# A change to a kernel

A Trainium2 kernel in raw Bass. Each change is traced through the code before it is run; then its result is given, and at the end why.

## The reference

~~~python
import numpy as np
import jax
import jax.numpy as jnp
def _softmax(x, axis=-1):
    return jax.nn.softmax(x, axis=axis)
def _gelu(x):
    return jax.nn.gelu(x, approximate=True)
def _silu(x):
    return jax.nn.silu(x)
def _sigmoid(x):
    return jax.nn.sigmoid(x)
def _layernorm(x, axis=-1, eps=1e-05):
    m = jnp.mean(x, axis=axis, keepdims=True)
    v = jnp.var(x, axis=axis, keepdims=True)
    return (x - m) / jnp.sqrt(v + eps)
def _scatter_add(tgt, idx, src, axis=0):
    return tgt.at[idx].add(src)
def _segment_sum(src, seg, n):
    return jax.ops.segment_sum(src, seg, n)
kernel_name = 'mk_adj_preln_d1_adj_r2_455312'
def setup_inputs(seed: int=0):
    np.random.seed(seed)
    _w = jnp.asarray
    def _rec_inputs():
        import jax
        import jax.numpy as jnp
        _gk = jax.random.key(seed)
        x = -0.0005207 + 1.001 * jax.random.normal(jax.random.fold_in(_gk, 1), (8192, 128), jnp.float32)
        _a = jax.random.bernoulli(jax.random.fold_in(_gk, 2), 0.000976562, (8192, 8192))
        _a = jnp.logical_or(_a, jnp.eye(8192, dtype=bool))
        _af = _a.astype(jnp.float32)
        _af = _af * jax.random.uniform(jax.random.fold_in(_gk, 3), (8192, 8192), jnp.float32, 0.05, 1)
        adj = _af
        return (x, adj)
    x, adj = _rec_inputs()
    def _L0_gnn_setup():
        import jax, jax.numpy as jnp
        import numpy as np
        ALPHA = 0.1
        N, F = (8192, 128)
        key = jax.random.key(seed)
        k1, k2, k3 = jax.random.split(key, 3)
        x = jax.random.normal(k1, (N, F), dtype=jnp.float32)
        adj = jax.random.uniform(k2, (N, N), dtype=jnp.float32)
        h = jax.random.normal(k3, (N, F), dtype=jnp.float32)
        return {'x': x, 'adj': adj, 'h': h}
    _L0_gnn_all = _L0_gnn_setup()
    _L0_gnn_in = {k: v for k, v in _L0_gnn_all.items() if k in ('h',)}
    del _L0_gnn_all
    return {'x': x, 'adj': adj, 'L0_gnn_h': _L0_gnn_in['h']}
def reference(x, adj, L0_gnn_h):
    import jax
    import jax.numpy as jnp
    def _L0_gnn_ref(x, adj, h):
        import jax, jax.numpy as jnp
        import numpy as np
        ALPHA = 0.1
        N, F = (8192, 128)
        return (1.0 - ALPHA) * (adj @ x) + ALPHA * h
    h = jnp.maximum(_layernorm(x, axis=-1), 0.0)
    x = x + _L0_gnn_ref(h, adj, L0_gnn_h)
    return x
_drawn_inputs = setup_inputs
def setup_inputs(seed=0):
    import zlib
    import numpy as np
    out = dict(_drawn_inputs(seed))
    spreads = {}
    factors = {}
    for name, (base, spread) in spreads.items():
        noise = np.random.default_rng([zlib.crc32(name.encode()), seed]).standard_normal(out[name].shape)
        drawn = base * np.exp(spread * noise) if base else spread * noise
        out[name] = jnp.asarray(drawn.astype(out[name].dtype))
    for name, factor in factors.items():
        out[name] = (out[name] * factor).astype(out[name].dtype)
    return out
~~~

## The kernel

This version passes the check below. Lines that stand in the diff are not repeated here, as marked.

~~~python
import concourse.bass as bass
from concourse import mybir
from contextlib import ExitStack
def gnn_layer_kernel(nc: bass.Bass, x: bass.AP, adj: bass.AP, L0_gnn_h: bass.AP, out: bass.AP):
    fp32 = mybir.dt.float32
    fp32r = mybir.dt.float32r
    ALU = mybir.AluOpType
    ACT = mybir.ActivationFunctionType
    ALPHA, EPS = 0.1, 1e-5
# ... lines 10 to 89 stand in the diff
    ctx = ExitStack()
# ... lines 91 to 140 stand in the diff
        res_summed = sem("res_summed")
# ... lines 142 to 462 stand in the diff
    import numpy as _np
    import concourse.bacc as _bacc
    from concourse import mybir as _mybir
    from concourse.bass_utils import run_bass_kernel_spmd as _run
    nc = _bacc.Bacc("TRN2", target_bir_lowering=False, num_devices=1)
    arrays, args = {}, []
    for name in _INS:
        a = _np.ascontiguousarray(inputs[name])
        arrays[f"in_{name}_dram"] = a
        args.append(nc.dram_tensor(f"in_{name}_dram", a.shape, _mybir.dt.from_np(a.dtype), kind="ExternalInput").ap())
    for i, (shape, dtype) in enumerate(_OUTS):
        dt = _mybir.dt.from_np(_np.dtype(dtype))
        args.append(nc.dram_tensor(f"out_{i}_dram", shape, dt, kind="ExternalOutput").ap())
    gnn_layer_kernel(nc, *args)
    r = _run(nc, [arrays], core_ids=[0])
    got = tuple(r.results[0][f"out_{i}_dram"] for i in range(len(_OUTS)))
    return got[0]
~~~

## The check

Each version is built for the chip and then run in the instruction-level simulator with its race detector on. The run must end, and the outputs must be finite and agree with the reference within bounds. A version can fail by a data race, a semaphore race, a deadlock, NaN or inf, wrong values, a read of memory that it has not written, or a refusal by the build. The simulator fills memory that was never written with NaN and refuses most reads of bytes that still belong to an earlier tile.

## Change 1, to the kernel above

~~~diff
--- before.py
+++ after.py
@@ -10,80 +10,49 @@
     P, QUAD = 128, 32
     N, F = x.shape
     NQ = P // QUAD
-    KQ = N // NQ
     CHUNK = 512
     CHUNKS = N // CHUNK
     BLOCKS = CHUNK // QUAD
-    W = 256
-    WINDOWS = KQ // W
-    TILES = W // QUAD
-    PAIRS = TILES // 2
+    W = 512
+    WINDOWS = N // NQ // W
+    PAIRS = W // QUAD // 2
     CPAIRS = WINDOWS * PAIRS
-    ADJ_RING = 4
-    AHEAD = ADJ_RING - 1
-    X_RING = 4
-    RING = 4
-    RAW_RING = 4
-    PLAIN_RING = 4
+    S = CHUNK // P
+    LOADED = 16 * NQ
+    ADJ_RING = 3
+    PLAIN_RING = 2
+    RAW_RING = 5
+    HIGH_RING = 4
+    TURN_RING = 2
+    LOW_LAG = 3
+    VECTOR_LAG = 2
     PIECES = 2
     PW = W // PIECES
-    S = CHUNK // P
-    LOADED = 16 * NQ
-    COPY_AT = 2
-    WRITE_AT = 5
-    STORE_AT = 6
-    FIRST_COPY_AT = 0
-    FIRST_WRITE_AT = 2
-    FIRST_STORE_AT = 3
-    def is_split(w, g):
-        return g >= 2 if w == 0 else g % 2 == 0 or (g == 1 and w in (2, 3, 5, 6))
-    def on_vector(w, g):
-        return g == 1 and w in (2, 5)
-    class Turn:
-        def __init__(self, chunks, windows):
-            self.chunks, self.windows = chunks, windows
-            pairs = [(v, g) for v in range(WINDOWS) for g in range(PAIRS)]
-            self.split = [(v, g) for v, g in pairs if is_split(windows[v], g)]
-            self.plain = [(v, g) for v, g in pairs if not is_split(windows[v], g)]
-            self.on_vector = [(v, g) for v, g in pairs if on_vector(windows[v], g)]
-            self.on_gpsimd = [(v, g) for v, g in self.split if (v, g) not in self.on_vector]
-    HALF = WINDOWS // 2
-    OPENING = [Turn([v % 2 for v in range(WINDOWS)], [b * HALF + v // 2 for v in range(WINDOWS)])
-               for b in range(2)]
-    REGULAR = Turn(None, list(range(WINDOWS)))
-    SPLITS, PLAINS = len(REGULAR.split), len(REGULAR.plain)
-    VECTORS, GPSIMDS = len(REGULAR.on_vector), len(REGULAR.on_gpsimd)
-    assert SPLITS % RING == 0 and SPLITS % RAW_RING == 0 and PLAINS % PLAIN_RING == 0
-    for turn in OPENING:
-        assert len(turn.split) == SPLITS and len(turn.on_vector) == VECTORS
-    assert not is_split(0, 0) and not is_split(WINDOWS - 1, PAIRS - 1)
-    assert not any(on_vector(w, PAIRS - 1) for w in range(WINDOWS))
-    def turn_of(b):
-        if isinstance(b, int) and b < 3:
-            return (OPENING + [REGULAR])[b], (OPENING[:1] + OPENING)[b]
-        return REGULAR, REGULAR
-    def place(b, v):
-        turn, _ = turn_of(b)
-        return (turn.chunks[v] if turn.chunks else b), turn.windows[v]
-    H_SPLIT, H_PLAIN = REGULAR.split, REGULAR.plain
-    MOMENTS_BEFORE = (2, 0)
-    ROOT_AT = (1, 0)
-    SCALES_AFTER = (3, 1)
-    def next_layernorm(b, v):
-        if isinstance(b, int) and b < 2 and v % 2 == 0 and turn_of(b)[0].windows[v] + 1 < WINDOWS:
-            return turn_of(b)[0].windows[v] + 1
-        return None
-    def pair(b, v, g):
-        return b * CPAIRS + v * PAIRS + g
-    def held_slot_before(split, b, v, g):
-        turn, before = turn_of(b)
-        pairs, earlier = (turn.split, before.split) if split else (turn.plain, before.plain)
-        i = pairs.index((v, g)) - (RING if split else PLAIN_RING)
-        if i >= 0:
-            return pair(b, *pairs[i])
-        return None if isinstance(b, int) and b == 0 else pair(b - 1, *earlier[i])
+    KINDS = ("PGGDGPGG" "PGGDGPGG" "PGGDGPPG" "PGGDGPGG")
+    SPLIT_K = [k for k in range(CPAIRS) if KINDS[k] != "P"]
+    PLAIN_K = [k for k in range(CPAIRS) if KINDS[k] == "P"]
+    assert KINDS[-1] == "G" and len(KINDS) == CPAIRS
+    ORDER = [(u, w * PAIRS + g) for w in range(WINDOWS) for u in range(2) for g in range(PAIRS)]
+    ORDER += [(u, k) for u in range(2, CHUNKS) for k in range(CPAIRS)]
+    PLACES = len(ORDER)
+    KIND = [KINDS[k] for _, k in ORDER]
+    SPLITS = [s for s in range(PLACES) if KIND[s] != "P"]
+    PLAINS = [s for s in range(PLACES) if KIND[s] == "P"]
+    POOLS = [s for s in range(PLACES) if KIND[s] == "G"]
+    VECTORS = [s for s in range(PLACES) if KIND[s] == "D"]
+    NTH_SPLIT = {s: i for i, s in enumerate(SPLITS)}
+    NTH_PLAIN = {s: i for i, s in enumerate(PLAINS)}
+    NTH_POOL = {s: i for i, s in enumerate(POOLS)}
+    NTH_VECTOR = {s: i for i, s in enumerate(VECTORS)}
+    END = {u: max(s for s in range(PLACES) if ORDER[s][0] == u) for u in range(CHUNKS)}
+    GROUPS = 8
+    TILES = 8
+    GP = TILES // 2
+    BEGIN = [None, 0, 6, 10, 20, 25, 36, 41]
+    ROOT_AFTER, RECIP_AFTER, SCALE_AFTER, H_AFTER, H_LOW_AFTER = 1, 2, 3, 6, 8
+    COPY_AFTER, BACK_AFTER, WRITE_AFTER, STORE_AFTER = 7, 10, 14, 18
     adj_v = adj.rearrange("(u j r) (q w c) -> u q w r j c", j=BLOCKS, r=QUAD, q=NQ, w=WINDOWS)
-    x_k = x.rearrange("(q w t c) f -> q w c t f", q=NQ, w=WINDOWS, c=QUAD)
+    x_k = x.rearrange("(q l t c) f -> q l c t f", q=NQ, l=GROUPS, c=QUAD)
     x_m = x.rearrange("(u p s) f -> u p s f", p=P, s=S)
     h_m = L0_gnn_h.rearrange("(u p s) f -> u p s f", p=P, s=S)
     out_m = out.rearrange("(u p s) f -> u p s f", p=P, s=S)
@@ -91,50 +60,56 @@
     with ctx:
         def sb(name, shape, dt=fp32):
             return ctx.enter_context(nc.sbuf_tensor(name, shape, dt))
+        def ps(name, shape):
+            return ctx.enter_context(nc.psum_tensor(name, shape, fp32))
         def sem(name):
             return ctx.enter_context(nc.semaphore(name))
         adj_sb = sb("adj_sb", [P, ADJ_RING, BLOCKS, W])
         plain_t = sb("plain_t", [P, PLAIN_RING, 2, CHUNK])
+        raw_at = -(-nc.sbuf_base // 32) * 32
         raw_t = sb("raw_t", [P, RAW_RING, 2, CHUNK])
-        a_hi = sb("a_hi", [P, RING, 2, CHUNK], fp32r)
-        a_lo = sb("a_lo", [P, RING, 2, CHUNK], fp32r)
-        x_sb = sb("x_sb", [P, X_RING, TILES, F])
-        h_plain = sb("h_plain", [P, PLAINS, 2, F])
-        h_hi = sb("h_hi", [P, SPLITS, 2, F], fp32r)
-        h_lo = sb("h_lo", [P, SPLITS, 2, F], fp32r)
-        acc_sb = sb("acc_sb", [P, CHUNK])
-        x_res = sb("x_res", [P, S, F])
-        h_res = sb("h_res", [P, S, F])
-        out_sb = sb("out_sb", [P, S, F])
+        a_lo = nc.alloc_sbuf_tensor_at("a_lo", [P, RAW_RING, 2, CHUNK], fp32r, offset=raw_at)
+        a_hi = sb("a_hi", [P, HIGH_RING, 2, CHUNK], fp32r)
+        h_plain = sb("h_plain", [P, len(PLAIN_K), 2, F])
+        h_hi = sb("h_hi", [P, len(SPLIT_K), 2, F], fp32r)
+        h_lo = sb("h_lo", [P, len(SPLIT_K), 2, F], fp32r)
+        scratch = sb("scratch", [P, 4, CHUNK])
         ident = sb("ident", [P, P])
+        eps = sb("eps", [P, 1])
         stats = sb("stats", [P, TILES, 6])
-        moments = sb("moments", [P, WINDOWS, TILES, 2])
-        var_eps = sb("var_eps", [P, WINDOWS, TILES])
-        root = sb("root", [P, WINDOWS, TILES])
-        recip = sb("recip", [P, TILES])
+        moments = sb("moments", [P, 2, TILES, 2])
+        root = sb("root", [P, 2, TILES])
+        recip = sb("recip", [P, 2, TILES])
+        var_eps = sb("var_eps", [P, TILES])
+        minus_mean = sb("minus_mean", [P, TILES])
         newton = sb("newton", [P, TILES])
-        rstd = sb("rstd", [P, WINDOWS, TILES])
-        shift = sb("shift", [P, WINDOWS, TILES])
-        acc = ctx.enter_context(nc.psum_tensor("acc", [P, 2, CHUNK], fp32))
-        back = ctx.enter_context(nc.psum_tensor("back", [P, S, F], fp32))
+        rstd = sb("rstd", [P, 2, TILES])
+        shift = sb("shift", [P, 2, TILES])
+        acc = ps("acc", [P, 2, CHUNK])
+        turned = ps("turned", [P, TURN_RING, 2, CHUNK])
+        back = ps("back", [P, 2, CHUNK])
+        x_sb = scratch[:, :, :].rearrange("p (l a) (t f) -> p l (a t) f", l=2, f=F)
+        acc_sb, x_res, h_res, out_sb = (scratch[:, i, :] for i in range(4))
         first_piece_loaded = [sem(f"first_piece_loaded{b}") for b in range(PIECES)]
-        last_piece_loaded = [sem(f"last_piece_loaded{b}") for b in range(PIECES)]
         window_loaded = [sem(f"window_loaded{w}") for w in range(ADJ_RING)]
-        x_loaded = [sem(f"x_loaded{w}") for w in range(WINDOWS)]
-        ident_zeroed = sem("ident_zeroed")
+        x_loaded = [sem(f"x_loaded{w}") for w in range(GROUPS)]
+        const_ready = sem("const_ready")
         ident_ready = sem("ident_ready")
-        stat_step = sem("stat_step")
-        var_ready = sem("var_ready")
+        stats_ready = sem("stats_ready")
+        moments_ready = sem("moments_ready")
         root_ready = sem("root_ready")
+        recip_ready = sem("recip_ready")
+        scale_step = sem("scale_step")
         scales_ready = sem("scales_ready")
         h_ready = sem("h_ready")
         h_hi_ready = sem("h_hi_ready")
         h_lo_ready = sem("h_lo_ready")
-        pair_transposed = sem("pair_transposed")
+        pair_turned = sem("pair_turned")
         a_hi_ready = sem("a_hi_ready")
-        a_lo_gpsimd = sem("a_lo_gpsimd")
-        a_lo_vector = sem("a_lo_vector")
-        pair_used = sem("pair_used")
+        low_by_pool = sem("low_by_pool")
+        low_by_vector = sem("low_by_vector")
+        pair_fed = sem("pair_fed")
+        low_used = sem("low_used")
         acc_copied = sem("acc_copied")
         turned_back = sem("turned_back")
         res_loaded = sem("res_loaded")
@@ -142,321 +117,303 @@
         out_ready = sem("out_ready")
         out_stored = sem("out_stored")
         block = ctx.enter_context(nc.Block())
-        def load_window(eng, quadrants, b, v):
-            u, w = place(b, v)
+        def load_window(eng, quadrants, v):
+            u, k = ORDER[v * PAIRS]
             for q in quadrants:
                 eng.dma_start(adj_sb[q * QUAD:(q + 1) * QUAD, v % ADJ_RING, :, :],
-                              adj_v[u, q, w]).then_inc(window_loaded[v % ADJ_RING], 16)
-        def load_in_pieces(eng, quadrants, b, v, loaded):
-            u, w = place(b, v)
-            for k in range(PIECES):
+                              adj_v[u, q, k // PAIRS]).then_inc(window_loaded[v % ADJ_RING], 16)
+        def load_first_window(eng, quadrants):
+            for b in range(PIECES):
                 for q in quadrants:
-                    eng.dma_start(adj_sb[q * QUAD:(q + 1) * QUAD, v % ADJ_RING, :, k * PW:(k + 1) * PW],
-                                  adj_v[u, q, w, :, :, k * PW:(k + 1) * PW]).then_inc(loaded[k], 16)
-        def wait_for_low_part(eng, b, v, g):
-            turn, _ = turn_of(b)
-            if (v, g) in turn.on_vector:
-                eng.wait_ge(a_lo_vector, b * VECTORS + turn.on_vector.index((v, g)) + 1)
+                    eng.dma_start(adj_sb[q * QUAD:(q + 1) * QUAD, 0, :, b * PW:(b + 1) * PW],
+                                  adj_v[0, q, 0, :, :, b * PW:(b + 1) * PW]).then_inc(first_piece_loaded[b], 16)
+        def wait_window_free(eng, v):
+            eng.wait_ge(pair_turned, (v - ADJ_RING + 1) * PAIRS)
+        def wait_low(eng, s):
+            if KIND[s] == "D":
+                eng.wait_ge(low_by_vector, NTH_VECTOR[s] + 1)
             else:
-                eng.wait_ge(a_lo_gpsimd, b * GPSIMDS + turn.on_gpsimd.index((v, g)) + 1)
+                eng.wait_ge(low_by_pool, NTH_POOL[s] + 1)
+        def pairs_of_group(lg):
+            return range(lg * GP, (lg + 1) * GP)
+        def h_tiles_made(lg):
+            return (lg + 1) * TILES
+        @block.sync
+        def _(sp):
+            def load_x_group(lg):
+                if lg >= 2:
+                    sp.wait_ge(h_ready, h_tiles_made(lg - 2))
+                for q in (0, 2, 1, 3):
+                    sp.dma_start(x_sb[q * QUAD:(q + 1) * QUAD, lg % 2, :, :], x_k[q, lg]).then_inc(x_loaded[lg], 16)
+            load_x_group(0)
+            load_first_window(sp, (0, 1))
+            load_x_group(1)
+            x_after_window = {2: (2,), 3: (3,), 4: (4, 5), 6: (6, 7)}
+            for v in range(1, PLACES // PAIRS):
+                if v >= ADJ_RING:
+                    wait_window_free(sp, v)
+                load_window(sp, (0, 1), v)
+                for lg in x_after_window.get(v, ()):
+                    load_x_group(lg)
         @block.gpsimd
         def _(pool):
-            nc.gpsimd.memset(ident[:, :], 0.0).then_inc(ident_zeroed, 1)
-            pool.wait_ge(ident_zeroed, 1)
+            steps = [0]
+            def step(ins):
+                steps[0] += 1
+                ins.then_inc(scale_step, 1)
+                pool.wait_ge(scale_step, steps[0])
+            def layernorm_scales(lg):
+                i = lg % 2
+                pool.wait_ge(moments_ready, lg + 1)
+                nc.gpsimd.tensor_scalar(var_eps[:, :], moments[:, i, :, 1], EPS, 1.0, ALU.add, ALU.mult)
+                step(nc.gpsimd.tensor_scalar(minus_mean[:, :], moments[:, i, :, 0], -1.0, 0.0, ALU.mult, ALU.add))
+                pool.wait_ge(recip_ready, lg + 1)
+                step(nc.gpsimd.tensor_tensor(newton[:, :], recip[:, i, :], recip[:, i, :], ALU.mult))
+                step(nc.gpsimd.tensor_tensor(newton[:, :], newton[:, :], var_eps[:, :], ALU.mult))
+                step(nc.gpsimd.tensor_scalar(newton[:, :], newton[:, :], -0.5, 1.5, ALU.mult, ALU.add))
+                step(nc.gpsimd.tensor_tensor(rstd[:, i, :], recip[:, i, :], newton[:, :], ALU.mult))
+                nc.gpsimd.tensor_tensor(shift[:, i, :], minus_mean[:, :], rstd[:, i, :],
+                                        ALU.mult).then_inc(scales_ready, 1)
+            def low_part(s):
+                i = NTH_SPLIT[s]
+                pool.wait_ge(a_hi_ready, i + 1)
+                nc.gpsimd.tensor_tensor(a_lo[:, i % RAW_RING, :, :], raw_t[:, i % RAW_RING, :, :],
+                                        a_hi[:, i % HIGH_RING, :, :].bitcast(fp32),
+                                        ALU.subtract).then_inc(low_by_pool, 1)
+            nc.gpsimd.memset(eps[:, :], EPS).then_inc(const_ready, 1)
+            nc.gpsimd.memset(ident[:, :], 0.0).then_inc(const_ready, 1)
+            pool.wait_ge(const_ready, 2)
             nc.gpsimd.affine_select(out=ident[:, :], in_=ident[:, :], compare_op=ALU.not_equal, fill=1.0,
                                     base=0, pattern=[[-1, P]], channel_multiplier=1).then_inc(ident_ready, 1)
-            def low_part(b, v, g):
-                i = turn_of(b)[0].split.index((v, g))
-                pool.wait_ge(a_hi_ready, b * SPLITS + i + 1)
-                nc.gpsimd.tensor_tensor(a_lo[:, i % RING, :, :], raw_t[:, i % RAW_RING, :, :],
-                                        a_hi[:, i % RING, :, :].bitcast(fp32), ALU.subtract).then_inc(a_lo_gpsimd, 1)
-            def low_part_of_h(k):
-                w, g = H_SPLIT[k]
-                pool.wait_ge(h_hi_ready, k + 1)
-                nc.gpsimd.tensor_tensor(h_lo[:, k, :, :], x_sb[:, w % X_RING, 2 * g:2 * g + 2, :],
-                                        h_hi[:, k, :, :].bitcast(fp32), ALU.subtract).then_inc(h_lo_ready, 1)
-            for b in range(2):
-                for v, g in OPENING[b].split:
-                    if v % 2 == 0:
-                        low_part_of_h(H_SPLIT.index((OPENING[b].windows[v], g)))
-                    if (v, g) in OPENING[b].on_gpsimd:
-                        low_part(b, v, g)
-            with pool.Fori(2, CHUNKS) as b:
-                for v, g in REGULAR.on_gpsimd:
-                    low_part(b, v, g)
-        @block.sync
-        def _(sp):
-            def load_x_window(w):
-                for q in (0, 2, 1, 3):
-                    sp.dma_start(x_sb[q * QUAD:(q + 1) * QUAD, w % X_RING, :, :], x_k[q, w]).then_inc(x_loaded[w], 16)
-            load_x_window(0)
-            load_in_pieces(sp, (0, 1), 0, 0, first_piece_loaded)
-            for b in range(2):
-                for v in range(WINDOWS):
-                    w = next_layernorm(b, v)
-                    if w is not None:
-                        if w >= X_RING:
-                            sp.wait_ge(h_ready, (w - X_RING + 1) * TILES)
-                            sp.wait_ge(h_lo_ready, sum(of <= w - X_RING for of, _ in H_SPLIT))
-                        load_x_window(w)
-                    if b or v:
-                        if b or v >= ADJ_RING:
-                            sp.wait_ge(pair_transposed, pair(b, v - ADJ_RING + 1, 0))
-                        load_window(sp, (0, 1), b, v)
-            with sp.Fori(2, CHUNKS - 1) as b:
-                for v in range(WINDOWS):
-                    sp.wait_ge(pair_transposed, pair(b, v - ADJ_RING + 1, 0))
-                    load_window(sp, (0, 1), b, v)
-            for v in range(WINDOWS):
-                sp.wait_ge(pair_transposed, pair(CHUNKS - 1, v - ADJ_RING + 1, 0))
-                if v < WINDOWS - 1:
-                    load_window(sp, (0, 1), CHUNKS - 1, v)
-                else:
-                    load_in_pieces(sp, (0, 1), CHUNKS - 1, v, last_piece_loaded)
+            layernorm_scales(0)
+            for s in range(PLACES):
+                for lg in range(1, GROUPS):
+                    if s == BEGIN[lg] + SCALE_AFTER:
+                        layernorm_scales(lg)
+                if KIND[s] == "G":
+                    low_part(s)
         @block.scalar
         def _(act):
-            load_in_pieces(act, (2, 3), 0, 0, first_piece_loaded)
-            load_window(act, (2, 3), 0, 1)
-            def load_ahead(b, v, last):
-                if isinstance(b, int) and b == 0 and v == 0:
-                    for ahead in range(2, AHEAD + 1):
-                        load_window(act, (2, 3), 0, ahead)
-                elif v + AHEAD < WINDOWS:
-                    act.wait_ge(pair_transposed, pair(b, v, 0))
-                    if last and v + AHEAD == WINDOWS - 1:
-                        load_in_pieces(act, (2, 3), b, v + AHEAD, last_piece_loaded)
-                    else:
-                        load_window(act, (2, 3), b, v + AHEAD)
-                elif not last:
-                    act.wait_ge(pair_transposed, pair(b, v, 0))
-                    load_window(act, (2, 3), b + 1, v + AHEAD - WINDOWS)
-            def take_root(w):
-                act.wait_ge(var_ready, w + 1)
-                nc.scalar.activation(root[:, w, :], var_eps[:, w, :], ACT.Sqrt).then_inc(root_ready, 1)
-            def make_h(w, g):
-                act.wait_ge(scales_ready, w + 1)
+            def take_root(lg):
+                if lg == 0:
+                    act.wait_ge(const_ready, 2)
+                act.wait_ge(moments_ready, lg + 1)
+                nc.scalar.activation(root[:, lg % 2, :], moments[:, lg % 2, :, 1], ACT.Sqrt,
+                                     bias=eps[:, :]).then_inc(root_ready, 1)
+            def make_h(k):
+                lg, j = k // GP, k % GP
+                act.wait_ge(scales_ready, lg + 1)
+                if KINDS[k] == "P":
+                    to = h_plain[:, PLAIN_K.index(k), :, :]
+                else:
+                    n = SPLIT_K.index(k)
+                    bank = n % 2
+                    to = back[:, bank, 0:2 * F].rearrange("p (t f) -> p t f", f=F)
+                    if n >= 2:
+                        act.wait_ge(h_lo_ready, n - 1)
                 for i in range(2):
-                    t = 2 * g + i
-                    x_tile = x_sb[:, w % X_RING, t, :]
-                    to = x_tile if is_split(w, g) else h_plain[:, H_PLAIN.index((w, g)), i, :]
-                    nc.scalar.activation(to, x_tile, ACT.Relu, bias=shift[:, w, t:t + 1],
-                                         scale=rstd[:, w, t:t + 1]).then_inc(h_ready, 1)
-                if is_split(w, g):
-                    act.wait_ge(h_ready, w * TILES + 2 * g + 2)
-                    nc.scalar.copy(h_hi[:, H_SPLIT.index((w, g)), :, :],
-                                   x_sb[:, w % X_RING, 2 * g:2 * g + 2, :]).then_inc(h_hi_ready, 1)
-            def high_part(b, v, g):
-                i = turn_of(b)[0].split.index((v, g))
-                act.wait_ge(pair_transposed, pair(b, v, g) + 1)
-                held = held_slot_before(True, b, v, g)
-                if held is not None:
-                    act.wait_ge(pair_used, held + 1)
-                nc.scalar.copy(a_hi[:, i % RING, :, :], raw_t[:, i % RAW_RING, :, :]).then_inc(a_hi_ready, 1)
-            def load_residual(u, very_first):
-                if not very_first:
+                    t = 2 * j + i
+                    last = nc.scalar.activation(to[:, i, :], x_sb[:, lg % 2, t, :], ACT.Relu,
+                                                bias=shift[:, lg % 2, t:t + 1], scale=rstd[:, lg % 2, t:t + 1])
+                    last.then_inc(h_ready, 1)
+                if KINDS[k] != "P":
+                    act.wait_ge(h_ready, 2 * k + 2)
+                    nc.scalar.copy(h_hi[:, n, :, :], to).then_inc(h_hi_ready, 1)
+            def high_part(s):
+                i = NTH_SPLIT[s]
+                act.wait_ge(pair_turned, s + 1)
+                if i >= HIGH_RING:
+                    before = SPLITS[i - HIGH_RING]
+                    act.wait_ge(pair_fed, before + 1)
+                    wait_low(act, before)
+                if KIND[s] == "D":
+                    raw = turned[:, NTH_VECTOR[s] % TURN_RING, :, :]
+                else:
+                    raw = raw_t[:, i % RAW_RING, :, :]
+                nc.scalar.copy(a_hi[:, i % HIGH_RING, :, :], raw).then_inc(a_hi_ready, 1)
+            def load_residual(u):
+                if u == 0:
+                    act.wait_ge(h_ready, h_tiles_made(GROUPS - 1))
+                else:
                     act.wait_ge(out_ready, u)
-                    act.wait_ge(out_stored, 16 * u)
-                act.dma_start(x_res[:, :, :], x_m[u]).then_inc(res_loaded, 16)
-                act.dma_start(h_res[:, :, :], h_m[u]).then_inc(res_loaded, 16)
-            def copy_acc(u, parity, very_first):
-                act.wait_ge(pair_used, pair(1, WINDOWS - 1, 0) if very_first else pair(u + 1, 0, 0))
-                if not very_first:
+                act.dma_start(x_res.rearrange("p (s f) -> p s f", f=F), x_m[u]).then_inc(res_loaded, 16)
+                act.dma_start(h_res.rearrange("p (s f) -> p s f", f=F), h_m[u]).then_inc(res_loaded, 16)
+            def copy_acc(u):
+                act.wait_ge(low_used, NTH_SPLIT[END[u]] + 1)
+                if u > 0:
                     act.wait_ge(turned_back, u)
-                nc.scalar.copy(acc_sb[:, :], acc[:, parity, :]).then_inc(acc_copied, 1)
+                nc.scalar.copy(acc_sb, acc[:, u % 2, :]).then_inc(acc_copied, 1)
             def store(u):
                 act.wait_ge(out_ready, u + 1)
-                act.dma_start(out_m[u], out_sb[:, :, :]).then_inc(out_stored, 16)
-            def split_turn(b, parity, last=False):
-                opening = isinstance(b, int) and b < 2
-                for v in range(WINDOWS):
-                    load_ahead(b, v, last)
-                    if isinstance(b, int) and b == 1 and v == 0:
-                        load_residual(0, True)
-                    elif not opening and v == 0 and not (isinstance(b, int) and b == 2):
-                        load_residual(b - 1, False)
-                    for g in range(PAIRS):
-                        if opening and v % 2 == 0:
-                            make_h(place(b, v)[1], g)
-                        if is_split(place(b, v)[1], g):
-                            high_part(b, v, g)
-                        if next_layernorm(b, v) is not None and g == ROOT_AT[b > 0 or v > 0]:
-                            take_root(next_layernorm(b, v))
-                    if isinstance(b, int) and b == 2 and v == FIRST_COPY_AT:
-                        copy_acc(0, 0, True)
-                    if not opening and v == COPY_AT:
-                        copy_acc(b - 1, 1 - parity, False)
-                    if isinstance(b, int) and b == 2 and v == FIRST_STORE_AT:
-                        store(0)
-                        load_residual(1, False)
-                    elif not opening and v == STORE_AT:
-                        store(b - 1)
-                        if last:
-                            load_residual(b, False)
+                act.dma_start(out_m[u], out_sb.rearrange("p (s f) -> p s f", f=F)).then_inc(out_stored, 16)
+            load_first_window(act, (2, 3))
+            for v in range(1, ADJ_RING):
+                load_window(act, (2, 3), v)
             take_root(0)
-            for b in range(4):
-                split_turn(b, b % 2)
-            with act.Fori(2, CHUNKS // 2 - 1) as two:
-                split_turn(2 * two, 0)
-                split_turn(2 * two + 1, 1)
-            split_turn(CHUNKS - 2, 0)
-            split_turn(CHUNKS - 1, 1, last=True)
-            copy_acc(CHUNKS - 1, 1, False)
-            store(CHUNKS - 1)
+            for s in range(PLACES + STORE_AFTER):
+                if s % PAIRS == 0 and ADJ_RING <= s // PAIRS + ADJ_RING - 1 < PLACES // PAIRS:
+                    wait_window_free(act, s // PAIRS + ADJ_RING - 1)
+                    load_window(act, (2, 3), s // PAIRS + ADJ_RING - 1)
+                for lg in range(1, GROUPS):
+                    if s == BEGIN[lg] + ROOT_AFTER:
+                        take_root(lg)
+                for k in pairs_of_group(0):
+                    if s == k:
+                        make_h(k)
+                for lg in range(1, GROUPS):
+                    for k in pairs_of_group(lg):
+                        if s == (k if lg == 1 else BEGIN[lg] + H_AFTER + k % GP):
+                            make_h(k)
+                if s in NTH_SPLIT:
+                    high_part(s)
+                for u in range(CHUNKS):
+                    if s == END[u] + COPY_AFTER:
+                        if u == 0:
+                            load_residual(0)
+                        copy_acc(u)
+                    if s == END[u] + STORE_AFTER:
+                        store(u)
+                        if u + 1 < CHUNKS:
+                            load_residual(u + 1)
             act.wait_ge(out_stored, 16 * CHUNKS)
         @block.vector
         def _(dve):
-            steps = [0]
-            def step(ins):
-                steps[0] += 1
-                ins.then_inc(stat_step, 1)
-                dve.wait_ge(stat_step, steps[0])
-            def layernorm_moments(w):
-                dve.wait_ge(x_loaded[w], LOADED)
+            def layernorm_moments(lg):
+                dve.wait_ge(x_loaded[lg], LOADED)
                 for t in range(TILES):
-                    last = nc.vector.bn_stats(stats[:, t, :], x_sb[:, w % X_RING, t, :])
-                step(last)
+                    last = nc.vector.bn_stats(stats[:, t, :], x_sb[:, lg % 2, t, :])
+                last.then_inc(stats_ready, 1)
+                dve.wait_ge(stats_ready, lg + 1)
+                if lg >= 2:
+                    dve.wait_ge(scales_ready, lg - 1)
                 for t in range(TILES):
-                    last = nc.vector.bn_aggr(moments[:, w, t, :], stats[:, t, :])
-                step(last)
-                nc.vector.tensor_scalar(var_eps[:, w, :], moments[:, w, :, 1], EPS, None,
-                                        ALU.add).then_inc(var_ready, 1)
-            def layernorm_scales(w):
-                dve.wait_ge(root_ready, w + 1)
-                step(nc.vector.reciprocal(recip[:, :], root[:, w, :]))
-                step(nc.vector.tensor_tensor(newton[:, :], var_eps[:, w, :], recip[:, :], ALU.mult))
-                step(nc.vector.tensor_tensor(newton[:, :], newton[:, :], root[:, w, :], ALU.add))
-                step(nc.vector.tensor_scalar(newton[:, :], newton[:, :], 0.5, None, ALU.mult))
-                step(nc.vector.reciprocal(rstd[:, w, :], newton[:, :]))
-                nc.vector.scalar_tensor_tensor(out=shift[:, w, :], in0=moments[:, w, :, 0], scalar=-1.0,
-                                               in1=rstd[:, w, :], op0=ALU.mult,
-                                               op1=ALU.mult).then_inc(scales_ready, 1)
-            def transpose_pair(b, v, g):
-                turn, before = turn_of(b)
-                if (v, g) in turn.split:
-                    i = turn.split.index((v, g))
+                    last = nc.vector.bn_aggr(moments[:, lg % 2, t, :], stats[:, t, :])
+                last.then_inc(moments_ready, 1)
+            def layernorm_recip(lg):
+                dve.wait_ge(root_ready, lg + 1)
+                nc.vector.reciprocal(recip[:, lg % 2, :], root[:, lg % 2, :]).then_inc(recip_ready, 1)
+            def low_part_of_h(k):
+                n = SPLIT_K.index(k)
+                dve.wait_ge(h_hi_ready, n + 1)
+                made = back[:, n % 2, 0:2 * F].rearrange("p (t f) -> p t f", f=F)
+                nc.vector.tensor_tensor(h_lo[:, n, :, :], made, h_hi[:, n, :, :].bitcast(fp32),
+                                        ALU.subtract).then_inc(h_lo_ready, 1)
+            def turn_pair(s):
+                g = s % PAIRS
+                slot = s // PAIRS % ADJ_RING
+                if s < PAIRS:
+                    if g % (PAIRS // PIECES) == 0:
+                        dve.wait_ge(first_piece_loaded[g // (PAIRS // PIECES)], LOADED)
+                elif g == 0:
+                    loads = s // PAIRS // ADJ_RING + (slot > 0)
+                    dve.wait_ge(window_loaded[slot], loads * LOADED)
+                blocks = adj_sb[:, slot, :, 2 * g * QUAD:2 * (g + 1) * QUAD]
+                if KIND[s] == "P":
+                    i = NTH_PLAIN[s]
+                    to = plain_t[:, i % PLAIN_RING, :, :]
+                    if i >= PLAIN_RING:
+                        dve.wait_ge(pair_fed, PLAINS[i - PLAIN_RING] + 1)
+                elif KIND[s] == "G":
+                    i = NTH_SPLIT[s]
                     to = raw_t[:, i % RAW_RING, :, :]
                     if i >= RAW_RING:
-                        wait_for_low_part(dve, b, *turn.split[i - RAW_RING])
-                    elif not (isinstance(b, int) and b == 0):
-                        wait_for_low_part(dve, b - 1, *before.split[i - RAW_RING])
-                else:
-                    i = turn.plain.index((v, g))
-                    to = plain_t[:, i % PLAIN_RING, :, :]
-                    held = held_slot_before(False, b, v, g)
-                    if held is not None:
-                        dve.wait_ge(pair_used, held + 1)
-                blocks = adj_sb[:, v % ADJ_RING, :, 2 * g * QUAD:2 * (g + 1) * QUAD]
+                        dve.wait_ge(low_used, i - RAW_RING + 1)
+                else:
+                    to = turned[:, NTH_VECTOR[s] % TURN_RING, :, :]
                 nc.vector.transpose(to.rearrange("p t (j r) -> p t j r", r=QUAD),
-                                    blocks.rearrange("p j (t c) -> p t j c", c=QUAD)).then_inc(pair_transposed, 1)
-            def low_part(b, v, g):
-                i = turn_of(b)[0].split.index((v, g))
-                dve.wait_ge(a_hi_ready, b * SPLITS + i + 1)
-                nc.vector.tensor_tensor(a_lo[:, i % RING, :, :], raw_t[:, i % RAW_RING, :, :],
-                                        a_hi[:, i % RING, :, :].bitcast(fp32), ALU.subtract).then_inc(a_lo_vector, 1)
-            def transpose_window(b, v, pieces=None):
-                turn, _ = turn_of(b)
-                if pieces is None:
-                    loads = b * (WINDOWS // ADJ_RING) + v // ADJ_RING + (v % ADJ_RING > 0)
-                    dve.wait_ge(window_loaded[v % ADJ_RING], loads * LOADED)
-                for g in range(PAIRS):
-                    if pieces is not None and g % (PAIRS // PIECES) == 0:
-                        dve.wait_ge(pieces[g // (PAIRS // PIECES)], LOADED)
-                    w = next_layernorm(b, v)
-                    if w is not None and g == MOMENTS_BEFORE[b > 0 or v > 0]:
-                        layernorm_moments(w)
-                    transpose_pair(b, v, g)
-                    if g > 0 and (v, g - 1) in turn.on_vector:
-                        low_part(b, v, g - 1)
-                    if w is not None and g == SCALES_AFTER[b > 0 or v > 0]:
-                        layernorm_scales(w)
+                                    blocks.rearrange("p j (t c) -> p t j c", c=QUAD)).then_inc(pair_turned, 1)
+            def low_part(s):
+                i = NTH_SPLIT[s]
+                dve.wait_ge(a_hi_ready, i + 1)
+                if i >= RAW_RING:
+                    dve.wait_ge(low_used, i - RAW_RING + 1)
+                nc.vector.tensor_tensor(a_lo[:, i % RAW_RING, :, :], turned[:, NTH_VECTOR[s] % TURN_RING, :, :],
+                                        a_hi[:, i % HIGH_RING, :, :].bitcast(fp32),
+                                        ALU.subtract).then_inc(low_by_vector, 1)
             def write_out(u):
                 dve.wait_ge(res_loaded, 32 * (u + 1))
-                nc.vector.scalar_tensor_tensor(out=x_res[:, :, :], in0=h_res[:, :, :], scalar=ALPHA,
-                                               in1=x_res[:, :, :], op0=ALU.mult, op1=ALU.add).then_inc(res_summed, 1)
+                dve.wait_ge(turned_back, u + 1)
+                nc.vector.scalar_tensor_tensor(out=back[:, 0, :], in0=back[:, 0, :], scalar=1.0 - ALPHA,
+                                               in1=x_res, op0=ALU.mult, op1=ALU.add).then_inc(res_summed, 1)
                 dve.wait_ge(res_summed, u + 1)
-                dve.wait_ge(turned_back, u + 1)
-                nc.vector.scalar_tensor_tensor(out=out_sb[:, :, :], in0=back[:, :, :], scalar=1.0 - ALPHA,
-                                               in1=x_res[:, :, :], op0=ALU.mult, op1=ALU.add).then_inc(out_ready, 1)
+                if u > 0:
+                    dve.wait_ge(out_stored, 16 * u)
+                nc.vector.scalar_tensor_tensor(out=out_sb, in0=h_res, scalar=ALPHA, in1=back[:, 0, :],
+                                               op0=ALU.mult, op1=ALU.add).then_inc(out_ready, 1)
             layernorm_moments(0)
-            layernorm_scales(0)
-            for b in range(3):
-                for v in range(WINDOWS):
-                    transpose_window(b, v, None if b or v else first_piece_loaded)
-                    if b == 2 and v == FIRST_WRITE_AT:
-                        write_out(0)
-                    if b == 2 and v == WRITE_AT:
-                        write_out(1)
-            with dve.Fori(3, CHUNKS - 1) as b:
-                for v in range(WINDOWS):
-                    transpose_window(b, v)
-                    if v == WRITE_AT:
-                        write_out(b - 1)
-            for v in range(WINDOWS):
-                transpose_window(CHUNKS - 1, v, last_piece_loaded if v == WINDOWS - 1 else None)
-                if v == WRITE_AT:
-                    write_out(CHUNKS - 2)
-            write_out(CHUNKS - 1)
+            layernorm_recip(0)
+            for s in range(PLACES + WRITE_AFTER + 1):
+                if s < PLACES:
+                    turn_pair(s)
+                if s >= VECTOR_LAG and s - VECTOR_LAG in NTH_VECTOR:
+                    low_part(s - VECTOR_LAG)
+                for lg in range(1, GROUPS):
+                    if s == BEGIN[lg]:
+                        layernorm_moments(lg)
+                    if s == BEGIN[lg] + RECIP_AFTER:
+                        layernorm_recip(lg)
+                for k in range(CPAIRS):
+                    lg = k // GP
+                    if s == (k if lg < 2 else BEGIN[lg] + H_LOW_AFTER + k % GP) and KINDS[k] != "P":
+                        low_part_of_h(k)
+                for u in range(CHUNKS):
+                    if s == END[u] + WRITE_AFTER:
+                        write_out(u)
         @block.tensor
         def _(pe):
-            def multiply_plain(b, v, g, parity):
-                u, w = place(b, v)
-                pe.wait_ge(pair_transposed, pair(b, v, g) + 1)
-                i_slot = turn_of(b)[0].plain.index((v, g)) % PLAIN_RING
+            def feed(s):
+                u, k = ORDER[s]
+                if u >= 2 and k == 0:
+                    pe.wait_ge(acc_copied, u - 1)
+                if KIND[s] == "P":
+                    pe.wait_ge(pair_turned, s + 1)
+                    if u == 0:
+                        pe.wait_ge(h_ready, 2 * k + 2)
+                    slot = NTH_PLAIN[s] % PLAIN_RING
+                    for i in range(2):
+                        last = nc.tensor.matmul(acc[:, u % 2, :], h_plain[:, PLAIN_K.index(k), i, :],
+                                                plain_t[:, slot, i, :], start=(k == 0 and i == 0), stop=False)
+                else:
+                    n = SPLIT_K.index(k)
+                    slot = NTH_SPLIT[s] % HIGH_RING
+                    pe.wait_ge(a_hi_ready, NTH_SPLIT[s] + 1)
+                    if u == 0:
+                        pe.wait_ge(h_hi_ready, n + 1)
+                    for i in range(2):
+                        nc.tensor.matmul(acc[:, u % 2, :], h_hi[:, n, i, :], a_hi[:, slot, i, :],
+                                         start=(k == 0 and i == 0), stop=False)
+                    if u == 0:
+                        pe.wait_ge(h_lo_ready, n + 1)
+                    for i in range(2):
+                        last = nc.tensor.matmul(acc[:, u % 2, :], h_lo[:, n, i, :], a_hi[:, slot, i, :],
+                                                start=False, stop=False)
+                last.then_inc(pair_fed, 1)
+            def feed_low(s):
+                u, k = ORDER[s]
+                wait_low(pe, s)
+                slot = NTH_SPLIT[s] % RAW_RING
                 for i in range(2):
-                    t = 2 * g + i
-                    if isinstance(b, int) and b < 2 and v % 2 == 0:
-                        pe.wait_ge(h_ready, w * TILES + t + 1)
-                    last = nc.tensor.matmul(acc[:, parity, :], h_plain[:, H_PLAIN.index((w, g)), i, :],
-                                            plain_t[:, i_slot, i, :],
-                                            start=(w == 0 and t == 0), stop=(w == WINDOWS - 1 and t == TILES - 1))
-                last.then_inc(pair_used, 1)
-            def multiply_split(b, v, g, parity):
-                u, w = place(b, v)
-                k = H_SPLIT.index((w, g))
-                n = turn_of(b)[0].split.index((v, g))
-                makes_h = isinstance(b, int) and b < 2 and v % 2 == 0
-                if makes_h:
-                    pe.wait_ge(h_hi_ready, k + 1)
-                pe.wait_ge(a_hi_ready, b * SPLITS + n + 1)
-                for i in range(2):
-                    nc.tensor.matmul(acc[:, parity, :], h_hi[:, k, i, :], a_hi[:, n % RING, i, :],
-                                     start=False, stop=False)
-                if makes_h:
-                    pe.wait_ge(h_lo_ready, k + 1)
-                for i in range(2):
-                    nc.tensor.matmul(acc[:, parity, :], h_lo[:, k, i, :], a_hi[:, n % RING, i, :],
-                                     start=False, stop=False)
-                wait_for_low_part(pe, b, v, g)
-                for i in range(2):
-                    last = nc.tensor.matmul(acc[:, parity, :], h_hi[:, k, i, :], a_lo[:, n % RING, i, :],
-                                            start=False, stop=False)
-                last.then_inc(pair_used, 1)
-            def turn_back(u, very_first):
+                    last = nc.tensor.matmul(acc[:, u % 2, :], h_hi[:, SPLIT_K.index(k), i, :], a_lo[:, slot, i, :],
+                                            start=False, stop=(s == END[u] and i == 1))
+                last.then_inc(low_used, 1)
+            def turn_back(u):
                 pe.wait_ge(acc_copied, u + 1)
-                if not very_first:
+                if u == 0:
+                    pe.wait_ge(ident_ready, 1)
+                else:
                     pe.wait_ge(out_ready, u)
-                columns = acc_sb[:, :].rearrange("f (p s) -> f s p", s=S)
-                for s in range(S):
-                    last = nc.tensor.transpose(back[:, s, :], columns[:, s, :], ident[:, :])
+                columns = acc_sb.rearrange("f (p s) -> f s p", s=S)
+                for i in range(S):
+                    last = nc.tensor.transpose(back[:, 0, i * F:(i + 1) * F], columns[:, i, :], ident[:, :])
                 last.then_inc(turned_back, 1)
-            def multiply_turn(b, parity):
-                opening = isinstance(b, int) and b < 2
-                if not opening:
-                    pe.wait_ge(acc_copied, b - 1)
-                for v in range(WINDOWS):
-                    for g in range(PAIRS):
-                        multiply = multiply_split if is_split(place(b, v)[1], g) else multiply_plain
-                        multiply(b, v, g, v % 2 if opening else parity)
-                    if v == COPY_AT and not opening:
-                        turn_back(b - 1, False)
-            multiply_turn(0, None)
-            multiply_turn(1, None)
-            pe.wait_ge(ident_ready, 1)
-            turn_back(0, True)
-            with pe.Fori(1, CHUNKS // 2) as two:
-                multiply_turn(2 * two, 0)
-                multiply_turn(2 * two + 1, 1)
-            turn_back(CHUNKS - 1, False)
+            for s in range(PLACES + BACK_AFTER + 1):
+                if s < PLACES:
+                    feed(s)
+                if s >= LOW_LAG and s - LOW_LAG in NTH_SPLIT:
+                    feed_low(s - LOW_LAG)
+                for u in range(CHUNKS):
+                    if s == END[u] + BACK_AFTER:
+                        turn_back(u)
 _INS = ['x', 'adj', 'L0_gnn_h']
 _OUTS = [((8192, 128), 'float32')]
 def kernel(**inputs):
~~~

### Trace

1. The hunks in order.
   - Constants: `W` 256→512, `ADJ_RING` 3, `PLAIN_RING` 2, `RAW_RING` 5, `HIGH_RING` 4. `KINDS` replaces `is_split`, and a flat `ORDER` of places replaces the turns.
   - Memory: `a_lo` is placed at `raw_at`, over `raw_t`. `x_sb`, `acc_sb`, `x_res`, `h_res` and `out_sb` become views of `scratch`. PSUM gains `turned`, and `back` has two banks.
   - Semaphores: `pair_fed`, `low_used`, `low_by_pool`, `low_by_vector`, `recip_ready`, `moments_ready` and others replace the old ones.
   - SP, Pool, ACT, DVE and PE programs: all unrolled over `PLACES`. Newton moves to Pool, and D pairs go through PSUM.

2. Constants. `WINDOWS`=8192/4/512=4, `PAIRS`=8, `CPAIRS`=32, `CHUNKS`=16. `KINDS` has 2+2+3+2=9 P, so there are 23 splits. Places 0–63 interleave u=0,1 by window, so `END[0]`=55, `END[1]`=63 and `END[15]`=511. The node index of h is q·2048+lg·256+j·64+i·32+c, which is k·64 plus the same terms in `adj_v`. The indices agree.

3. SBUF bytes per partition: adj 98304, plain 8192, raw 20480, a_hi 16384, h_plain 9216, h_hi and h_lo 23552 each, scratch 8192, ident 512. These total 208384. The small tensors add about 704, giving 209088, with `a_lo` sharing `raw_t`. The limit is about 212800, so about 3700 remain. The old kernel summed to about 211200. PSUM: 2+4+2 banks, exactly 8, each slot bank aligned. The placing call's internals are not printed. The offset is taken just before `raw_t` is allocated, and all earlier sizes are multiples of 32.

4. Does the alias destroy raw data too early? For G, DVE writes raw slot i%5, ACT copies it to `a_hi`, and Pool waits `a_hi_ready >= i+1`, then subtracts in place, element on element. PE reads it in `feed_low`. The next writer waits `low_used >= i - RAW_RING + 1`, which is feed_low of split i-5. A D pair writes `a_lo` under the same wait. Slot reuse is ordered, closed by that wait.

5. `a_hi` slot i%4: the ACT line `wait_ge(pair_fed, before + 1)` covers PE's reads, and `wait_low(act, before)` covers the Pool or DVE read. `feed_low` reads no `a_hi`. Plain slots: `pair_fed` counts every place in order, so `PLAINS[i-2]+1` is right.

6. `turned` slots are two banks each. DVE writes, ACT reads after `pair_turned >= s+1`, and DVE reads again after `a_hi_ready`. The write two D pairs later follows that DVE read through PE: `feed_low` waits `low_by_vector`, and DVE has since waited `low_used` past it. ACT's read precedes it by the `a_hi_ready` wait. No same-bank overlap of two engines follows. The low subtraction has one PSUM and one SBUF input. The PSUM write is fp32, a legal 4-byte dtype. The Trainium skill does not say whether a DVE write may span two banks.

7. `back`. ACT writes bank n%2 after `h_lo_ready >= n-1`, so the reader of split n-2 is done. DVE reads it after `h_hi_ready >= n+1`. The RAW inside ACT is covered by `wait_ge(h_ready, 2*k+2)`, as every k adds 2. Does `turn_back(0)` meet DVE's last read of h? PE itself waited `h_lo_ready` 23 at place 55, because `KINDS[-1]` is G. `write_out` waits `turned_back`, then `res_summed`, and the next `turn_back` waits `out_ready`. Each of its instructions has at most one PSUM input.

8. `scratch`. x group lg overwrites slot lg%2 after `h_ready >= 8(lg-1)`. bn_stats of lg-2 came earlier through moments, scales and h. `load_residual(0)` waits `h_ready` 64 and stands before `copy_acc(0)`, so no x tile is still needed. `out_sb` is written after `out_stored >= 16u`, and x_res/h_res are reloaded after `out_ready`. `acc_sb` is rewritten after `turned_back >= u`.

9. Layernorm slots lg%2. `moments`: DVE waits `scales_ready >= lg-1`, and ACT's read was met by `root_ready` before `recip`. `recip` is covered by the same scales wait. `rstd` and `shift`: Pool waits `moments_ready` for lg, which follows x_loaded[lg], which follows h_ready of group lg-2. `var_eps` has no increment of its own, but the next Pool instruction's `step` is waited on, and each core keeps its own partitions. The formula is r·(1.5-0.5·r²·(v+eps)), correct. `eps` is guarded by `const_ready` 2.

10. Deadlock at the start. Moments 1 runs at DVE place 0, root at ACT 1, recip at DVE 2, scales at Pool 3, and h of k=4 at ACT 4. x group 1 loads without a wait. Moments 2 at DVE 6 needs x group 2, behind `h_ready` 8 from ACT 0–3. Moments 3 at 10 needs window 3 (8 turned) and `h_ready` 16 from ACT 7. Both are met.

11. Middle. Moments 4 at 20 needs 16 turned and h of group 2 from ACT 12–15. Moments 5 at 25 needs h of group 3, ACT 16–19. Moments 6 at 36 needs 32 turned and ACT 26–29; moments 7 at 41 needs ACT 31–34. Tightest: `make_h(12)` at ACT 16 waits the low part of k=10 at DVE 6+8+2=16. DVE 16 needs feeds only up to place 12, and `h_hi_ready` 8 from `make_h(10)` at ACT 14. No cycle. Deadlines: k=16 is fed at 32 (h at 26, low at 28), and k=28 is fed at 52 (h at 47, low at 49).

12. Ring cycles. For a G pair, `turn_pair(s)` waits feed_low of a split at least five places back. PE does that after feed(≤s-2), which needs ACT s-2 and DVE low parts of h at or before s-2. All precede. A D low part at DVE s+2 is wanted by PE at s+3.

13. Chunk ends. copy_acc(0) at ACT 62 waits feed_low(55) at PE 58, and feed(64) waits `acc_copied` 1. turn_back(0) is PE 65, write_out DVE 69, store ACT 73. copy_acc(1) at 70 waits turned_back 1. turn_back(1) at PE 73 waits out_ready 1. Last: 521, 525 and 529, all inside their ranges 522, 526 and 530.

14. Accumulation flags: k=0 is P and starts each bank. The lagging `feed_low` of the previous chunk goes to the other bank. `stop` falls on END's low matmul, after all feeds of that chunk.

15. Semaphores. `window_loaded` slot 0 starts with window 3 (loads=1), slot 1 with window 1 (0+1), and window 4 waits 2·64. The reload is gated by `pair_turned >= (v-2)*8`, past DVE's earlier wait, so no foreign increments fill a count. `res_loaded` waits full totals 32(u+1), with the next load after `out_ready`. First pieces: four pairs per 256 columns, matching `g // 4`.

16. Weighing. No failure followed from any step. The riskiest new access is `a_lo` over `raw_t`, closed by `dve.wait_ge(low_used, i - RAW_RING + 1)` with `a_hi_ready` before the in-place subtraction. What remains open is the builder's view of the placed tensor and of transposes into two PSUM banks. The forecast is a pass.

Verdict before the run: it passes the check (chance of passing: 80 in 100).

### Result

The version passed the check. It also gave the right result on a Trainium2 chip.

## Why change 1 passed

A near version failed with a data race:

~~~text
RaceCondition: Single-core race (core 0)
READ(eps) without proper synchronization with prior op WRITE(eps) which is Pool instruction #5, but this READ is only synchronized with Pool instructions through #4.
Prior Instruction I-284 :  PL Memset out=[dt.float32@eps_set:[[1, 128], [1, 1]]] mode=Const constant=925353388  update:S[const_ready]++1
Current Instruction I-1021 : ACT Activation wait:S[moments_ready]>=1 out=[dt.float32@root_set:[[16, 128], [1, 8]]] in=[dt.float32@moments_set+1:[[32, 128], [2, 8]], dt.float32@eps_set:[[1, 128], [1, 1]], 1, 0] func=ActivationFunctionType.Sqrt  update:S[root_ready]++1
~~~

From that version to this one:

~~~diff
--- before.py
+++ after.py
@@ -196,4 +196,6 @@
         def _(act):
             def take_root(lg):
+                if lg == 0:
+                    act.wait_ge(const_ready, 2)
                 act.wait_ge(moments_ready, lg + 1)
                 nc.scalar.activation(root[:, lg % 2, :], moments[:, lg % 2, :, 1], ACT.Sqrt,
~~~

ACT's first `Sqrt` takes its bias from `eps`, which Pool fills. `act.wait_ge(moments_ready, lg + 1)` orders ACT behind DVE's `bn_aggr`. DVE has waited only on `x_loaded` and its own `stats_ready`, neither of which follows the Pool memset. The lines that keep it right are `if lg == 0:` and `act.wait_ge(const_ready, 2)`. The two memsets each add 1, so 2 means both are complete. Later groups follow on the same engine.

The near version lacks those two lines. Its message names the pair: Pool memset I-284 writing `eps_set` and updating `const_ready`, and ACT activation I-1021 waiting only for `moments_ready` at 1. The rule comes from the message and from the skill's account of engines that meet only through semaphores. What a chip would do without the wait is not run.

The other exposed place is `a_lo` laid over `raw_t`. `pool.wait_ge(a_hi_ready, i + 1)` puts ACT's read of the raw slot before the in-place subtraction, and `dve.wait_ge(low_used, i - RAW_RING + 1)` puts PE's read before the next write to the slot.

The trace in hindsight. The forecast was right. Step 9 decided it with "`eps` is guarded by `const_ready` 2"; step 4 closed the overlay.

Step 6 is false at "does not say whether a DVE write may span two banks": the SBUF page measures VectorE PSUM writes whose second block lands in the next bank.

Step 11 is false at "k=16 is fed at 32 (h at 26, low at 28)": k=16 is P and has no low part. The first split there, k=17, has its low part at 29 and is fed at 33.

Step 13 is false at "522, 526 and 530": ACT's last trip is 529.

Steps 3 and 16 left the placed tensor's build open, with no internals printed; the pass settles it here, and the chip's right result covers the wide transposes.

To carry over. When a change turns an immediate into a constant tile filled by another engine, check that the first reader is ordered behind that fill; a wait on the data operand's producer does not cover it where that producer runs on a third engine and has waited on nothing that follows the fill.
